# A change to a kernel

A Trainium2 kernel in raw Bass. Each change is traced through the code before it is run; then its result is given, and at the end why.

## The inputs

From the reference program:

~~~python
kernel_name = 'mk_vit_tower_d4_tok_img1024_r4_1d1927'
~~~

The reference program's inputs, by name, type and shape:

~~~text
x: float32 [16, 3, 96, 96]
L0_tok_cls_token: float32 [1, 1, 256]
L0_tok_cls_pos_embedding: float32 [1, 1, 256]
L0_tok_ln1_g: float32 [768]
L0_tok_ln1_b: float32 [768]
L0_tok_W: float32 [768, 256]
L0_tok_bias: float32 [256]
L0_tok_ln2_g: float32 [256]
L0_tok_ln2_b: float32 [256]
L0_attn_Wq: float32 [256, 256]
L0_attn_bq: float32 [256]
L0_attn_Wk: float32 [256, 256]
L0_attn_bk: float32 [256]
L0_attn_Wv: float32 [256, 256]
L0_attn_bv: float32 [256]
L0_attn_Wo: float32 [256, 256]
L0_attn_bo: float32 [256]
L0_attn_Weq: float32 [256, 256]
L0_attn_beq: float32 [256]
L0_attn_Wek: float32 [256, 256]
L0_attn_bek: float32 [256]
L0_attn_amp_w: float32 [16, 256]
L0_attn_amp_b: float32 [16]
L0_attn_ph_w: float32 [16, 256]
L0_attn_ph_b: float32 [16]
L0_attn_mix_w: float32 [16, 16, 16]
L0_attn_mix_b: float32 [16, 16]
L0_attn_ln_g: float32 [256]
L0_attn_ln_b: float32 [256]
L0_ffn_router_weight: float32 [16, 256]
L0_ffn_router_bias: float32 [16]
L0_ffn_gate_up_proj: float32 [16, 256, 512]
L0_ffn_gate_up_bias: float32 [16, 512]
L0_ffn_down_proj: float32 [16, 256, 256]
L0_ffn_down_bias: float32 [16, 256]
L1_attn_wq: float32 [2, 256, 128]
L1_attn_wk: float32 [2, 256, 128]
L1_attn_wv: float32 [2, 256, 128]
L1_attn_wo: float32 [2, 128, 256]
L1_ffn_Wr: float32 [256, 8]
L1_ffn_W1: float32 [8, 256, 352]
L1_ffn_W2: float32 [8, 256, 352]
L1_ffn_W3: float32 [8, 352, 256]
L2_attn_Wq: float32 [256, 256]
L2_attn_bq: float32 [256]
L2_attn_Wk: float32 [256, 256]
L2_attn_bk: float32 [256]
L2_attn_Wv: float32 [256, 256]
L2_attn_bv: float32 [256]
L2_attn_Wo: float32 [256, 256]
L2_attn_bo: float32 [256]
L2_ffn_w_ln1: float32 [256]
L2_ffn_w_ln2: float32 [256]
L2_ffn_W_kvd: float32 [256, 64]
L2_ffn_W_qd: float32 [256, 64]
L2_ffn_W_ku: float32 [64, 128]
L2_ffn_W_qu: float32 [64, 128]
L2_ffn_W_vu: float32 [64, 256]
L2_ffn_W_ropeq: float32 [64, 128]
L2_ffn_W_ropek: float32 [256, 128]
L2_ffn_W_o: float32 [256, 256]
L2_ffn_Wg_s: float32 [256, 256]
L2_ffn_Wu_s: float32 [256, 256]
L2_ffn_Wd_s: float32 [256, 256]
L2_ffn_Wg_r: float32 [7, 256, 256]
L2_ffn_Wu_r: float32 [7, 256, 256]
L2_ffn_Wd_r: float32 [7, 256, 256]
L2_ffn_W_router: float32 [256, 7]
L2_ffn_routing_bias: float32 [7]
L3_attn_in_proj_weight: float32 [768, 256]
L3_attn_in_proj_bias: float32 [768]
L3_attn_out_proj_weight: float32 [256, 256]
L3_attn_out_proj_bias: float32 [256]
L3_ffn_router_w: float32 [8, 256]
L3_ffn_w1: float32 [8, 256, 1024]
L3_ffn_w2: float32 [8, 1024, 256]
~~~

## The kernel

This version passes the check below. Parts that the changes do not touch are left out, as marked.

~~~python
from contextlib import ExitStack
import numpy as np
import concourse.bass as bass
from concourse import mybir
F32 = mybir.dt.float32
F32R = mybir.dt.float32r
U32 = mybir.dt.uint32
ALU = mybir.AluOpType
ACT = mybir.ActivationFunctionType
AX = mybir.AxisListType
P = 128
IMAGES, SEQ, D = 16, 37, 256
GRID, PATCH, CHANNELS = 6, 16, 3
PATCH_DIM = CHANNELS * PATCH * PATCH
TOKENS = IMAGES * SEQ
TILES = -(-TOKENS // P)
PADDED = TILES * P
# ... lines 18 to 20 left out
KT = D // P
PK = PATCH_DIM // P
HEADS, HD = 16, 16
HPT = P // HD
EPS = 1e-5
REP = 3
BLOCKS = -(-HEADS // REP)
PAIR = 64 + SEQ
L0_E, L0_TOP, L0_ALPHA, L0_LIMIT = 16, 4, 1.702, 7.0
L0_BIASES = 4
L1_E, L1_HID, L1_PAD = 8, 352, 384
L2_E = 8
L3_E, L3_FF, L3_TOP = 8, 1024, 2
CHUNK = TOKENS * L3_TOP // L3_E
# ... lines 35 to 37 left out
    at, out = 0, {}
    for name, width in parts:
# ... lines 40 to 53 left out
WEIGHT_AT, FIRST_COLS = offsets(WEIGHTS["tok"] + WEIGHTS["l0"])
# ... lines 55 to 57 left out
for layer in ("l1", "l3"):
    WEIGHT_AT.update({n: (FIRST_COLS + at, width) for n, (at, width) in offsets(WEIGHTS[layer])[0].items()})
WEIGHT_ROOM = FIRST_COLS + max(offsets(WEIGHTS[layer])[1] for layer in ("l1", "l3"))
COL_AT, COL_COLS = offsets([
    ("ln1_g", PK), ("ln1_b", PK), ("l0_bq", 2), ("l0_bk", 2), ("l0_beq", 2), ("l0_bek", 2), ("l0_bv", 2),
    ("l2_bq", 2), ("l2_bk", 2), ("w_ln1", 2), ("w_ln2", 2), ("l3_bq", 2), ("l3_bk", 2)])
ROW_AT, ROW_COLS = offsets([
# ... lines 65 to 67 left out
CONST_AT, CONST_COLS = offsets([
# ... lines 69 to 138 left out
def ordered(eng, sem, start=0):
    count = [0]
    def signal(ins):
        ins.then_inc(sem, 1)
        count[0] += 1
    def wait():
        eng.wait_ge(sem, start + count[0])
    def link(ins):
        signal(ins)
        wait()
    return link, signal, wait, count
def spread(ap, pattern, shape, **sizes):
    return ap.rearrange(pattern, **sizes).broadcast_to(shape)
# ... lines 152 to 162 left out
def build(nc, a, out):
    with ExitStack() as ctx:
        names = set()
        retired = []
        def sb(name, shape, dt=F32, where=ctx):
            return where.enter_context(nc.sbuf_tensor(name, shape, dt))
        def sem(name, where=None):
            assert name not in names
            names.add(name)
            if where is None:
                return ctx.enter_context(nc.semaphore(name))
            retired.append(nc.alloc_semaphore(name))
            return retired[-1]
# ... lines 176 to 180 left out
        w_sb = sb("w_sb", [P, WEIGHT_ROOM])
# ... lines 182 to 185 left out
        xn = sb("xn", [P, TILES, D])
# ... lines 187 to 190 left out
        def weight(name, k=KT):
            at, width = WEIGHT_AT[name]
            return w_sb[:, at:at + width].rearrange("p (k n) -> p k n", k=k)
# ... lines 194 to 196 left out
        def row(name, n=None):
            at, width = ROW_AT[name]
            return row_sb[:, at:at + (n or width)]
        def const(name):
            at, width = CONST_AT[name]
            return const_sb[:, at:at + width]
# ... lines 203 to 209 left out
        def group_stats(dve, link, signal, wait, bufs, src, tiles, s_var, rms=False, parts=1):
# ... lines 211 to 288 left out
                def _(dve):
                    vector(dve)
                @block.gpsimd
                def _(pool):
                    gpsimd(pool)
                @block.tensor
                def _(pe):
                    tensor(pe)
                @block.scalar
                def _(act):
                    scalar(act)
        def load(sp, layer):
            parts = WEIGHTS[layer]
# ... lines 302 to 313 stand in the diff
                pat_n = sb("pat_n", [P, TILES, PATCH_DIM], where=st)
                pat_fm = sb("pat_fm", [P, PK, PADDED], where=st)
                fixed = sb("tok_fixed", [P, TILES, D], where=st)
                s_pat = [sem(f"tok_pat{t}") for t in range(TILES)]
                s_chain, s_var, s_rstd, s_normed, s_turned, s_fm, s_fm_v, s_mm, s_fix, s_var2, s_rstd2, s_gain = (
                    sem(f"tok_{n}") for n in ("chain", "var", "rstd", "normed", "turned", "fm", "fm_v", "mm", "fix",
# ... lines 320 to 322 left out
                with nc.Block() as block:
                    @block.sync
                    def _(sp):
                        for t in range(TILES):
                            sp.dma_start(pat[:, t, :], a["patches"][:, t * PATCH_DIM:(t + 1) * PATCH_DIM])\
                                .then_inc(s_pat[t], 16)
                        load(sp, "l0")
# ... lines 330 to 335 stand in the diff
                            .then_inc(loaded["ident"], 16)
                        act.dma_start(col_sb[:, :], a["cols"]).then_inc(loaded["cols"], 16)
                        load(act, "tok")
# ... lines 339 to 473 left out
        def by_image(sp, v_rep, copies, s_vrep, parts):
            src = v_dram[0:TOKENS, :].rearrange("(b j) d -> j b d", j=SEQ)
            for part, (b0, b1) in enumerate(parts):
                for q in range(copies):
                    for j0, j1 in ((0, WIDE), (WIDE, SEQ)):
                        sp.dma_start(v_rep[q * SEQ + j0:q * SEQ + j1, b0:b1, :], src[j0:j1, b0:b1, :])\
                            .then_inc(s_vrep[part], 16)
# ... lines 481 to 496 left out
        def attend(tag, placed, later, ctx_fm, q_fm, k_fm, eq_fm=None, ek_fm=None, mask=None, mask_op=None, scale=1.0):
# ... lines 498 to 505 left out
            with ExitStack() as st:
# ... lines 507 to 521 left out
                with nc.Block() as block:
                    @block.sync
                    def _(sp):
                        place(sp, later)
# ... lines 526 to 628 left out
                    def _(dve):
# ... lines 630 to 634 left out
                        for n in range(pairs + 2):
# ... lines 636 to 652 left out
                            if 0 <= n - 2:
# ... lines 654 to 658 left out
                                    dve.wait_ge(s_ct, e - 1)
# ... lines 660 to 666 stand in the diff
            slots = 2 if both else 4
# ... lines 668 to 672 left out
            with ExitStack() as st:
# ... lines 674 to 682 left out
                with nc.Block() as block:
# ... lines 684 to 708 left out
                    def _(dve):
# ... lines 710 to 729 left out
                        for i, ((_, _, dst, bias, _, _), half) in enumerate(units):
# ... lines 731 to 742 left out
                            elif slot % 2:
# ... lines 744 to 747 left out
                                else:
                                    dve.tensor_scalar(dst, src, bias, None, ALU.add).then_inc(s_free[slot], 1)
# ... lines 750 to 755 stand in the diff
                                if slot % 2 == 0:
                                    act.wait_ge(s_unit, i + 1)
                                    act.activation(dst[:, c0:c0 + HALF], ps[:, slot, 0:HALF], ACT.Identity,
                                                   bias=0.0 if bias is None else bias).then_inc(s_free[slot], 1)
                                other_stage("act", act, i)
                        if swap:
                            for i in range(len(units)):
# ... lines 763 to 766 left out
                                for low, high in ((0, 64), (64, 0)):
                                    act.activation(swapped[low:low + 64, i % 2, :], ps[high:high + 64, slot, 0:HALF],
                                                   ACT.Copy).then_inc(s_swap, 1)
                    @block.gpsimd
                    def _(pool):
                        for p in pads:
# ... lines 773 to 778 stand in the diff
                                pool.wait_ge(s_t, i + 1)
                                pool.wait_ge(s_free[i % slots], i // slots + 1)
                                pool.tensor_tensor(dst[:, c0:c0 + HALF], t1[:, i % RING, :], t2[:, i % RING, :],
                                                   ALU.add).then_inc(s_sum, 1)
                        for i in range(len(units)):
# ... lines 784 to 789 stand in the diff
                                sp.dma_start(v_dram[t * P:(t + 1) * P, :], v_tm[:, t, :]).then_inc(s_vd, 16)
                            sp.wait_ge(s_vd, 16 * TILES)
                        other_stage("sp", sp, 0)
                        if then is not None:
                            then(sp)
        def plain(w_name, dst, bias=None):
            w = weight(w_name)
            return [([(w[:, k, m * P:(m + 1) * P], x_fm[:, k, :]) for k in range(KT)], None, dst[:, m, :],
# ... lines 798 to 804 stand in the diff
                s_mm, s_add, s_bias, s_var, s_rstd, s_off = (
                    sem(f"{tag}_{n}", st) for n in ("omm", "oadd", "obias", "ovar", "orstd", "ooff"))
                with nc.Block() as block:
                    @block.tensor
                    def _(pe):
                        for t in range(TILES):
                            for k in range(KT):
                                mm = pe.matmul(ps[:, 4 + t // 2, (t % 2) * D:(t % 2 + 1) * D],
                                               ctx_fm[:, k, t * P:(t + 1) * P],
                                               weight(w_name)[:, k, :], start=(k == 0), stop=(k == KT - 1))
                            if t % 2 or t == TILES - 1:
                                mm.then_inc(s_mm, 1)
                        tensor(pe)
                    @block.scalar
                    def _(act):
                        scalar(act)
                    @block.gpsimd
                    def _(pool):
                        if bias is not None:
                            for t in range(TILES):
                                pool.tensor_tensor(target[:, t, :], target[:, t, :], bias, ALU.add)\
                                    .then_inc(s_bias, 1)
                        if affine is not None:
                            for t in range(TILES):
                                pool.tensor_tensor(h[:, t, :], h[:, t, :], affine[1], ALU.add).then_inc(s_off, 1)
                        if two:
                            for g, tiles in enumerate(GROUPS):
                                pool.wait_ge(s_var, g + 1)
                                group_power(pool, stat_bufs["affine"], tiles, False, s_rstd)
                        gpsimd(pool)
                    @block.vector
                    def _(dve):
# ... lines 837 to 864 left out
                        def first(g):
                            affine_first(dve, link, signal, wait, target, s_mm, s_var,
                                         None if affine is None else affine[0], value, g)
# ... lines 868 to 878 stand in the diff
            amp = sb("mix_amp", [P, TILES, HEADS], where=st)
# ... lines 880 to 887 left out
            def tensor(pe, i):
# ... lines 889 to 895 left out
                if 0 <= t < TILES:
                    if t >= 3:
                        pe.wait_ge(s_sup, t - 2)
                    for k in range(KT):
                        mm = pe.matmul(ps[:, 5 + t % 3, k * D:(k + 1) * D], v_fm[:, k, t * P:(t + 1) * P],
# ... lines 901 to 906 stand in the diff
                    act.activation(ph[:, :, :], ap_[:, :, HEADS:], ACT.Tanh).then_inc(s_act, 1)
# ... lines 908 to 910 left out
            def vector(dve, i):
# ... lines 912 to 929 left out
                if 0 <= t < TILES:
# ... lines 931 to 936 left out
                    dve.tensor_tensor(
                        sup[:, t % 2, :, :, :, :].rearrange("p k i h d -> p (k i h) d"),
                        bank.rearrange("p (n d) -> p n d", d=HD),
# ... lines 940 to 945 stand in the diff
                    for j in range(2):
# ... lines 947 to 1101 left out
                    def _(sp):
                        place(sp, (1, 2))
                    @block.gpsimd
                    def _(pool):
                        def step(n, u, r, has):
                            if not has(n):
                                return
                            if has(n - 2):
                                pool.wait_ge(s_scores, n - 1)
                            for c in range(ON_POOL):
                                block_diagonal(pool, n, u, c).then_inc(s_kbd, 1)
                        pipeline(pool, groups, 0, step)
# ... lines 1114 to 1222 left out
        def latents(tag, lat, terms, prepare):
            with ExitStack() as st:
                s_mm, s_cp = sem(f"{tag}_mm", st), sem(f"{tag}_cp", st)
                with nc.Block() as block:
                    @block.tensor
                    def _(pe):
                        pe.wait_ge(loaded["mla"], 16)
                        for half in range(2):
                            for k, (w, src) in enumerate(terms):
                                mm = pe.matmul(ps[:, half, 0:HALF], w, src[:, half * HALF:(half + 1) * HALF],
                                               start=(k == 0), stop=(k == KT - 1))
                            mm.then_inc(s_mm, 1)
                    @block.scalar
                    def _(act):
                        for half in range(2):
                            act.wait_ge(s_mm, half + 1)
                            act.activation(lat[:, half * HALF:(half + 1) * HALF], ps[:, half, 0:HALF], ACT.Copy)\
                                .then_inc(s_cp, 1)
                    @block.gpsimd
# ... lines 1242 to 1258 stand in the diff
            rank = sb(f"{tag}_rank", [P, TILES, E], where=st)
            shape = [P, TILES, E, E]
            other, own = (spread(score, pattern, shape, o=1) for pattern in ("p t (o e) -> p t o e", "p t (e o) -> p t e o"))
            earlier = spread(const(f"earlier{E}"), "p (t e f) -> p t e f", shape, t=1, f=E)
            signal(dve.tensor_tensor(above[:, :, :, :], other, own, ALU.is_gt))
            link(dve.tensor_tensor(same[:, :, :, :], other, own, ALU.is_equal))
            link(dve.tensor_tensor(same[:, :, :, :], same[:, :, :, :], earlier, ALU.mult))
            link(dve.tensor_tensor(above[:, :, :, :], above[:, :, :, :], same[:, :, :, :], ALU.add))
            link(dve.tensor_reduce(rank[:, :, :], above[:, :, :, :], AX.X, ALU.add))
            return rank
        def router_of(tag, st, E, top, router, bias, gates, kind):
            lg = sb(f"{tag}_lg", [P, TILES, E], where=st)
            red = sb(f"{tag}_red", [P, TILES], where=st)
            s_mm, s_chain, s_raw, s_exp, s_fronts, s_gates = (
                sem(f"{tag}_r{n}", st) for n in ("mm", "chain", "raw", "exp", "fronts", "gates"))
            red3 = spread(red[:, :], "p (t o) -> p t o", [P, TILES, E], o=1)
            width = router.shape[2]
            many = E == 16
            if many:
                fronts = [sb(f"{tag}_front{i}", [P, TILES, 2 * E], where=st) for i in range(3)]
# ... lines 1279 to 1284 stand in the diff
                for t in range(TILES):
                    for k in range(KT):
                        mm = pe.matmul(ps[:, 7, t * width:(t + 1) * width], x_fm[:, k, t * P:(t + 1) * P],
# ... lines 1288 to 1309 left out
            def weigh(dve):
                link = order["link"]
                dve.wait_ge(s_exp, 1)
                if kind == "softmax":
                    link(dve.tensor_reduce(red[:, :], score, AX.X, ALU.add))
                    link(dve.reciprocal(red[:, :], red[:, :]))
                    link(dve.tensor_tensor(score, score, red3, ALU.mult))
# ... lines 1317 to 1325 stand in the diff
                    if t < TILES - 1:
                        signal(ins)
# ... lines 1328 to 1330 left out
                signal(dve.tensor_tensor(fronts[2][:, :, E:], score, limit, ALU.is_equal))
                signal(dve.tensor_tensor(fronts[0][:, :, E:], score, limit, ALU.is_equal))
# ... lines 1333 to 1341 stand in the diff
                    shift, src, dst = 2 * shift, dst, src
                count, equal = src[:, :, E:], fronts[2][:, :, E:]
                link(dve.tensor_tensor(count, count, spread(number[:, :], "p (t o) -> p t o", [P, TILES, E], o=1),
                                       ALU.add))
# ... lines 1346 to 1387 stand in the diff
                        def step(n, u, r, has):
                            if has(n - 2):
                                sp.wait_ge(s_wlo, n * 2 - 1)
                                if clipped:
# ... lines 1392 to 1408 stand in the diff
                        for part in (hid_hi, hid_lo):
                            pool.memset(part[:, :, :, TOKENS:].bitcast(F32), 0.0).then_inc(s_pads, 1)
# ... lines 1411 to 1426 left out
                    def _(pe):
# ... lines 1428 to 1439 left out
                        def step(n, u, r, has):
# ... lines 1441 to 1474 left out
                            if has(n - 1):
# ... lines 1476 to 1480 left out
                                for b in range(3):
# ... lines 1482 to 1489 left out
                                    mm.then_inc(s_down, 1)
# ... lines 1491 to 1493 left out
                    def _(act):
                        def up_high(n, u, r, has):
# ... lines 1496 to 1502 stand in the diff
                        def down_high(n, u, has):
# ... lines 1504 to 1510 stand in the diff
                        act.preload_act_table(ACT.Silu)
                        def step(n, u, r, has):
                            if has(n) and not (isinstance(n, int) and n == 0):
# ... lines 1514 to 1517 left out
                                def high(j):
                                    m, half, slot = j // 2, j % 2, j % 2
                                    act.wait_ge(s_hid, e * units + (j + 1))
                                    act.activation(hid_hi[:, v, m, half * HALF:(half + 1) * HALF], hid[:, slot, :],
                                                   ACT.Copy).then_inc(s_hhi, 1)
# ... lines 1523 to 1542 left out
                            if down_b is not None and isinstance(n, int) and n in (2, 3):
                                c0, c1 = ((0, 512), (512, PADDED))[n - 2]
                                act.wait_ge(s_gt, n - 1)
                                act.activation(gate_fm[:, c0:c1], ps[0:E, 7, 0:c1 - c0], ACT.Copy).then_inc(s_gfm, 1)
# ... lines 1547 to 1549 left out
                    def _(dve):
                        for k in range(KT):
                            dve.wait_ge(s_xhi, k + 1)
# ... lines 1553 to 1558 stand in the diff
                                    m, slot = j // 2, j % 2
                                    g = n * units + j
                                    dve.wait_ge(s_silu, g + 1)
                                    if has(n - 1) or j >= 2:
                                        dve.wait_ge(s_hlo, g - 1)
                                    if clipped:
                                        dve.wait_ge(s_clip, g + 1)
# ... lines 1566 to 1571 left out
                                for j in range(units):
                                    m, slot = j // 2, j % 2
                                    g = n * units + j
                                    if clipped:
# ... lines 1576 to 1583 left out
                                        dve.wait_ge(s_upb, g + 1)
                                        dve.tensor_scalar(up_sb[:, slot, :], up_sb[:, slot, :], L0_LIMIT, -L0_LIMIT,
                                                          ALU.min, ALU.max).then_inc(s_clip, 1)
                                        if j:
                                            hidden(j - 1)
                                        if j == units - 1:
# ... lines 1590 to 1612 stand in the diff
                            if has(n - 1) and has(n):
                                for b in range(3):
                                    add(n, b, has)
                            if down_b is not None and isinstance(n, int) and 3 <= n < 6:
                                dve.wait_ge(s_db, n - 2)
                                dve.wait_ge(s_acc, 3 * n)
# ... lines 1619 to 1622 left out
                        def add(n, b, has=lambda m: True):
# ... lines 1624 to 1626 left out
                            for t in range(*GROUPS[b]):
                                ins = dve.scalar_tensor_tensor(
# ... lines 1629 to 1639 left out
        def chunked_experts():
# ... lines 1641 to 1644 left out
            MT = L3_FF // P
            with ExitStack() as st:
# ... lines 1647 to 1686 left out
                with nc.Block() as block:
# ... lines 1688 to 1903 left out
                    def _(pool):
# ... lines 1905 to 1916 left out
                        for n in range(E + 2):
                            if n >= 2:
                                e = n - 2
                                pool.wait_ge(s_ytm, e + 1)
                                for q in range(2):
                                    pool.indirect_dma_start(
                                        y_dram, bass.IndirectOffsetOnAxis(ap=rows_u[:, e, 1, q:q + 1], axis=0),
# ... lines 1924 to 1931 stand in the diff
            placed = placed_values("l0a", st)
# ... lines 1933 to 1939 stand in the diff
                        pads=(q_fm[:, :, TOKENS:], eq_fm[:, :, TOKENS:], ek_fm[:, :, TOKENS:], v_fm[:, :, TOKENS:]), between=mixing,
# ... lines 1941 to 1956 stand in the diff
            for w, dst in (("l1_q", q_fm), ("l1_k", k_fm)):
                for terms, _, d, _, _, _ in plain(w, dst):
# ... lines 1959 to 1974 stand in the diff
            k_fm, ctx_fm = (sb(f"l2_{n}", [P, KT, PADDED], where=st) for n in ("k_fm", "ctx_fm"))
# ... lines 1976 to 1982 stand in the diff
            lat = sb("mla_lat_fm", [P, PADDED], where=st)
            q_fm = sb("mla_q_fm", [P, KT, Q_COLS], where=st)
            k_fm, ctx_fm = (sb(f"mla_{n}", [P, KT, PADDED], where=st) for n in ("k_fm", "ctx_fm"))
# ... lines 1986 to 1990 left out
            for m in range(KT):
# ... lines 1992 to 1994 left out
                jobs.append(([(one["k_lat"][:, f], lat)] + [(weight("mla_k")[:, k, f], x_fm[:, k, :]) for k in range(KT)],
                             [(weight("mla_krot")[:, k, f], x_fm[:, k, :]) for k in range(KT)], k_fm[:, m, :], None,
                             const("cos2"), const("sin2")))
# ... lines 1998 to 2009 stand in the diff
            q_fm = sb("l3_q_fm", [P, KT, Q_COLS], where=st)
            k_fm, ctx_fm = (sb(f"l3_{n}", [P, KT, PADDED], where=st) for n in ("k_fm", "ctx_fm"))
            placed = placed_across(st)
            project("l3p", "l3", plain("l3_q", q_fm, "l3_bq") + plain("l3_k", k_fm, "l3_bk"), value_terms("l3_v"),
# ... lines 2014 to 2020 stand in the diff
    return np.ascontiguousarray(w.reshape(-1, P, w.shape[1]).transpose(1, 0, 2)).reshape(P, -1)
# ... lines 2022 to 2024 left out
def under(w, above=0, total=P):
# ... lines 2026 to 2101 left out
    def experts(*parts):
        return np.ascontiguousarray(np.concatenate(
            [p.reshape(p.shape[0], -1, P, p.shape[2]).transpose(0, 2, 1, 3).reshape(p.shape[0], P, -1)
             for p in parts], 2))
# ... lines 2106 to 2135 left out
~~~

## The check

Each version is built for the chip and then run in the instruction-level simulator with its race detector on. The run must end, and the outputs must be finite and agree with the reference within bounds. A version can fail by a data race, a semaphore race, a deadlock, NaN or inf, wrong values, a read of memory that it has not written, or a refusal by the build. The simulator fills memory that was never written with NaN and refuses most reads of bytes that still belong to an earlier tile.

## Change 1, to the kernel above

~~~diff
--- before.py
+++ after.py
@@ -302,12 +302,13 @@
             to, at = WEIGHT_AT[parts[0][0]][0], WEIGHT_FROM[parts[0][0]][0]
             width = sum(WEIGHT_FROM[parts[-1][0]]) - at
             sp.dma_start(w_sb[:, to:to + width], a["weights"][:, at:at + width]).then_inc(loaded[layer], 16)
-        def load_next(layers):
-            with nc.Block() as block:
-                @block.sync
-                def _(sp):
-                    for layer in layers:
-                        load(sp, layer)
+        l0_width, l1_width, l3_width = 3 * KT * D, 2 * KT * L1_PAD + L1_PAD // P * D, 4096
+        expert_w = sb("expert_w", [P, 2, 4096])
+        s_w = [sem("expert_w0"), sem("expert_w1")]
+        fetched = [0, 0]
+        def fetch(sp, name, width, e, u):
+            sp.dma_start(expert_w[:, u, 0:width], a[name][bass.ds(e, 1), :, :].rearrange("e p n -> p (e n)"))\
+                .then_inc(s_w[u], 16)
         def tokens():
             with ExitStack() as st:
                 pat = sb("pat", [P, TILES, PATCH_DIM], where=st)
@@ -330,6 +331,8 @@
                         sp.dma_start(row_sb[:, FIRST_ROW:], a["rows"][:, FIRST_ROW:]
                                      .broadcast_to([P, ROW_COLS - FIRST_ROW])).then_inc(loaded["rows"], 16)
                         load(sp, "l1")
+                        for u in range(2):
+                            fetch(sp, "l0_experts", l0_width + L0_BIASES, u, u)
                     @block.scalar
                     def _(act):
                         act.dma_start(const_sb[:, 0:FIRST_CONST], a["consts"][:, 0:FIRST_CONST])\
@@ -660,7 +663,8 @@
                                 dve.tensor_tensor(ctx_tm[0:PAIR, e % 2, :, :], out3[:, :, 0:HD],
                                                   spread(recip[0:PAIR, e % 2, :], "p (h o) -> p h o",
                                                          [PAIR, HEADS, HD], o=1), ALU.mult).then_inc(s_ctx, 1)
-        def project(tag, layer, jobs, v_terms, v_bias=None, v_tm=None, pads=(), between=None, prepare=None, then=None):
+        def project(tag, layer, jobs, v_terms, v_bias=None, v_tm=None, pads=(), between=None, prepare=None, then=None, split=None,
+                    layers=()):
             rot = jobs[0][1] is not None
             swap = jobs[0][1] == "swap"
             both = rot and not swap
@@ -750,6 +754,8 @@
                             other_stage("dve", dve, i)
                     @block.scalar
                     def _(act):
+                        if split is not None:
+                            split[-2](act)
                         if not rot:
                             for i, ((_, _, dst, bias, _, _), half) in enumerate(units):
                                 slot, c0 = i % slots, half * HALF
@@ -773,6 +779,8 @@
                             pool.memset(p, 0.0).then_inc(s_pads, 1)
                         if prepare is not None:
                             prepare(pool)
+                        if split is not None:
+                            split[-1](pool)
                         if rot:
                             for i, ((_, _, dst, _, _, _), half) in enumerate(units):
                                 c0 = half * HALF
@@ -784,6 +792,8 @@
                             other_stage("pool", pool, i)
                     @block.sync
                     def _(sp):
+                        for name in layers:
+                            load(sp, name)
                         if own_v:
                             for t in range(TILES):
                                 sp.wait_ge(s_vout, t + 1)
@@ -798,7 +808,7 @@
                      None if bias is None else col(bias, m), None, None) for m in range(KT)]
         def value_terms(w_name):
             return [(weight(w_name)[:, k, :], x_fm[:, k, :]) for k in range(KT)]
-        def project_out(tag, ctx_fm, w_name, bias, target, norm_args, prefetch=None, affine=None, to=None):
+        def project_out(tag, ctx_fm, w_name, bias, target, norm_args, affine=None, to=None):
             two = affine is not None or to is not None
             vector, gpsimd, tensor, scalar = norm_parts(*norm_args)
             with ExitStack() as st:
@@ -868,11 +878,7 @@
                         if two:
                             first(0)
                         vector(dve, ready)
-                    if prefetch is not None:
-                        @block.sync
-                        def _(sp):
-                            prefetch(sp)
-        def mix_values(st, v_fm, v_tm):
+        def mix_values(st, v_fm, v_tm, split):
             PI = 3.1415925
             FIRST = 7
             ap_ = sb("mix_ap", [P, TILES, 2 * HEADS], where=st)
@@ -901,6 +907,8 @@
                                        weight("l0_mix")[:, k, :], start=True, stop=True)
                     mm.then_inc(s_mm, 1)
             def scalar(act, i):
+                if i == 6:
+                    split[-2](act)
                 if i == 4:
                     act.wait_ge(s_chain, 1)
                     act.activation(amp[:, :, :], ap_[:, :, 0:HEADS], ACT.Sigmoid).then_inc(s_act, 1)
@@ -940,6 +948,8 @@
                         spread(coef[:, t, :, :, :].rearrange("p k i h -> p (k i h)"), "p (n o) -> p n o",
                                [P, 2 * HEADS, HD], o=1), ALU.mult).then_inc(s_sup, 1)
             def gpsimd(pool, i):
+                if i == 6:
+                    split[-1](pool)
                 t = i - FIRST - 1
                 if 0 <= t < TILES:
                     pool.wait_ge(s_sup, t + 1)
@@ -1242,17 +1252,6 @@
                     def _(pool):
                         pool.memset(lat[:, TOKENS:], 0.0).then_inc(s_cp, 1)
                         prepare(pool)
-        expert_w = sb("expert_w", [P, 2, 4096])
-        s_w = [sem("expert_w0"), sem("expert_w1")]
-        fetched = [0, 0]
-        def fetch(sp, name, width, e, u):
-            sp.dma_start(expert_w[:, u, 0:width], a[name][bass.ds(e, 1), :, :].rearrange("e p n -> p (e n)"))\
-                .then_inc(s_w[u], 16)
-        def fetch_first(name, width):
-            def run(sp):
-                for e in range(2):
-                    fetch(sp, name, width, e, e)
-            return run
         def ranks(tag, st, link, signal, dve, score, E):
             above = sb(f"{tag}_above", [P, TILES, E, E], where=st)
             same = sb(f"{tag}_same", [P, TILES, E, E], where=st)
@@ -1279,6 +1278,10 @@
                 best = sb(f"{tag}_best", [P, TILES, 8], where=st)
                 above = sb(f"{tag}_above", [P, TILES, E], where=st)
                 number = sb(f"{tag}_number", [P, TILES], where=st)
+            else:
+                higher = sb(f"{tag}_higher", [P, TILES, E, E], where=st)
+                same = sb(f"{tag}_same", [P, TILES, E, E], where=st)
+                rank = sb(f"{tag}_rank", [P, TILES, E], where=st)
             score = lg[:, :, :]
             order = {}
             def logits(pe):
@@ -1317,9 +1320,11 @@
             def compare(dve):
                 link, signal = order["link"], order["signal"]
                 if not many:
-                    rank = ranks(tag, st, link, signal, dve, score, E)
-                    link(dve.tensor_scalar(rank[:, :, :], rank[:, :, :], float(top), None, ALU.is_lt))
-                    order["chosen"] = rank
+                    shape = [P, TILES, E, E]
+                    other = spread(score, "p t (o e) -> p t o e", shape, o=1)
+                    own = spread(score, "p t (e o) -> p t e o", shape, o=1)
+                    signal(dve.tensor_tensor(higher[:, :, :, :], other, own, ALU.is_gt))
+                    link(dve.tensor_tensor(same[:, :, :, :], other, own, ALU.is_equal))
                     return
                 for t in range(TILES):
                     ins = dve.max(best[:, t, :], score[:, t, :])
@@ -1333,9 +1338,13 @@
                 link(dve.tensor_tensor(above[:, :, :], score, limit, ALU.is_gt))
                 signal(dve.tensor_reduce(number[:, :], above[:, :, :], AX.X, ALU.add))
             def break_ties(dve):
+                link = order["link"]
                 if not many:
+                    earlier = spread(const(f"earlier{E}"), "p (t e f) -> p t e f", [P, TILES, E, E], t=1, f=E)
+                    link(dve.tensor_tensor(same[:, :, :, :], same[:, :, :, :], earlier, ALU.mult))
+                    link(dve.tensor_tensor(higher[:, :, :, :], higher[:, :, :, :], same[:, :, :, :], ALU.add))
+                    link(dve.tensor_reduce(rank[:, :, :], higher[:, :, :, :], AX.X, ALU.add))
                     return
-                link = order["link"]
                 shift, src, dst = 1, fronts[0], fronts[1]
                 while shift < E:
                     link(dve.tensor_tensor(dst[:, :, E:], src[:, :, E:], src[:, :, E - shift:2 * E - shift], ALU.add))
@@ -1346,42 +1355,64 @@
                 link(dve.scalar_tensor_tensor(out=equal, in0=count, scalar=float(top), in1=equal, op0=ALU.is_le,
                                               op1=ALU.mult))
                 link(dve.tensor_tensor(above[:, :, :], above[:, :, :], equal, ALU.add))
-                order["chosen"] = above
             def gate(dve):
                 link = order["link"]
-                link(dve.tensor_tensor(gates, order["chosen"][:, :, :], score, ALU.mult))
+                if many:
+                    link(dve.tensor_tensor(gates, above[:, :, :], score, ALU.mult))
+                else:
+                    link(dve.tensor_scalar(rank[:, :, :], rank[:, :, :], float(top), None, ALU.is_lt))
+                    link(dve.tensor_tensor(gates, rank[:, :, :], score, ALU.mult))
                 if kind == "sigmoid":
                     link(dve.tensor_reduce(red[:, :], gates, AX.X, ALU.add))
                     link(dve.reciprocal(red[:, :], red[:, :]))
                     link(dve.tensor_tensor(gates, gates, red3, ALU.mult))
                 dve.sem_inc(s_gates, 1)
             return logits, clear, squash, (raw, weigh, compare, break_ties, gate), s_gates
-        def experts(tag, w_in, E, mt, gates, routing, clipped=False, down_b=None, residual=None, shared=None):
+        def first_split(tag, mt, where, clipped=False):
+            up = 2 * KT * mt * P
+            up_hi, up_lo = (sb(f"{tag}_up0_{n}", [P, up], F32R, where=where) for n in ("hi", "lo"))
+            bias_sb = sb(f"{tag}_bias_sb", [P, 2, L0_BIASES], where=where) if clipped else None
+            s_whi, s_wlo, s_bias = (sem(f"{tag}_{n}", where) for n in ("whi", "wlo", "bias"))
+            ready = (1 + fetched[0]) * 16
+            def high(act):
+                act.wait_ge(s_w[0], ready)
+                act.activation(up_hi[:, :], expert_w[:, 0, 0:up], ACT.Copy).then_inc(s_whi, 1)
+                if clipped:
+                    at = up + mt * D
+                    act.activation(bias_sb[:, 0, :], expert_w[:, 0, at:at + L0_BIASES], ACT.Copy).then_inc(s_bias, 1)
+            def low(pool):
+                pool.wait_ge(s_whi, 1)
+                pool.tensor_tensor(up_lo[:, :], expert_w[:, 0, 0:up], up_hi[:, :].bitcast(F32), ALU.subtract)\
+                    .then_inc(s_wlo, 1)
+            return up_hi, up_lo, bias_sb, s_whi, s_wlo, s_bias, high, low
+        def experts(tag, w_in, E, mt, gates, routing, split, clipped=False, down_b=None, residual=None, shared=None,
+                    following=None):
             units = 2 * mt
             up_w, down_w = KT * mt * P, mt * D
             width = 2 * up_w + down_w
+            up_hi0, up_lo0, bias_sb, s_whi, s_wlo, s_bias, _, _ = split
             fetch_w = width + (L0_BIASES if clipped else 0)
             base = list(fetched)
             early = 6 if down_b is not None else 2
             with ExitStack() as st:
                 x_hi, x_lo = (sb(f"{tag}_x_{n}", [P, KT, PADDED], F32R, where=st) for n in ("hi", "lo"))
-                up_hi, up_lo = (sb(f"{tag}_up_{n}", [P, 2, 2 * up_w], F32R, where=st) for n in ("hi", "lo"))
+                up_hi1, up_lo1 = (sb(f"{tag}_up1_{n}", [P, 2 * up_w], F32R, where=st) for n in ("hi", "lo"))
+                up_hi, up_lo = (up_hi0, up_hi1), (up_lo0, up_lo1)
                 down_hi, down_lo = (sb(f"{tag}_down_{n}", [P, 2, down_w], F32R, where=st) for n in ("hi", "lo"))
                 hid_hi, hid_lo = (sb(f"{tag}_hid_{n}", [P, 2, mt, PADDED], F32R, where=st) for n in ("hi", "lo"))
-                bias_sb = sb(f"{tag}_bias_sb", [P, 2, L0_BIASES], where=st) if clipped else None
                 gate_sb, up_sb, hid = (sb(f"{tag}_{n}", [P, 2, HALF], where=st) for n in ("gate_sb", "up_sb", "hid"))
                 gate_fm = sb(f"{tag}_gate_fm", [E, PADDED], where=st) if down_b is not None else None
                 factor = sb(f"{tag}_factor", [P, TILES, E], where=st) if clipped else gates
-                (s_pads, s_whi, s_wlo, s_up, s_gate, s_upb, s_clip, s_silu, s_hid, s_hhi, s_hlo, s_down, s_acc, s_gt,
-                 s_gfm, s_db, s_dbadd, s_xhi, s_xlo, s_scaled, s_bias, s_sum) = (
-                    sem(f"{tag}_{n}", st) for n in ("pads", "whi", "wlo", "up", "gate", "upb", "clip", "silu", "hid",
+                (s_pads, s_up, s_gate, s_upb, s_clip, s_silu, s_hid, s_hhi, s_hlo, s_down, s_acc, s_gt,
+                 s_gfm, s_db, s_dbadd, s_xhi, s_xlo, s_scaled, s_sum) = (
+                    sem(f"{tag}_{n}", st) for n in ("pads", "up", "gate", "upb", "clip", "silu", "hid",
                                                     "hhi", "hlo", "down", "acc", "gt", "gfm", "db", "dbadd", "xhi",
-                                                    "xlo", "scaled", "bias", "sum"))
+                                                    "xlo", "scaled", "sum"))
                 logits, clear_fronts, squash, (raw, weigh, compare, break_ties, gate), s_gates = routing(st)
                 vector, gpsimd, tensor, scalar = norm_parts(h, xn)
                 def wa(part, u, which, k, m):
                     at = which * up_w + k * mt * P + m * P
-                    return part[:, u, at:at + P]
+                    return part[u][:, at:at + P]
                 with nc.Block() as block:
                     @block.sync
                     def _(sp):
@@ -1392,17 +1423,23 @@
                                     sp.wait_ge(s_bias, n)
                                 fetch(sp, w_in, fetch_w, n, u)
                         pipeline(sp, E, 0, step)
+                        if following is not None:
+                            name, next_width = following
+                            for u in range(2):
+                                sp.wait_ge(s_wlo, 2 * E - 1 + u)
+                                if clipped:
+                                    sp.wait_ge(s_bias, E - 1 + u)
+                                fetch(sp, name, next_width, u, u)
                     @block.gpsimd
                     def _(pool):
                         def up_low(n, u):
-                            pool.wait_ge(s_whi, 1 if isinstance(n, int) and n == 0 else 2 * n)
-                            pool.tensor_tensor(up_lo[:, u, :], expert_w[:, u, 0:2 * up_w], up_hi[:, u, :].bitcast(F32),
+                            pool.wait_ge(s_whi, 2 * n)
+                            pool.tensor_tensor(up_lo[u][:, :], expert_w[:, u, 0:2 * up_w], up_hi[u][:, :].bitcast(F32),
                                                ALU.subtract).then_inc(s_wlo, 1)
                         def down_low(n, u, E_last):
                             pool.wait_ge(s_whi, n * 2 + (2 if E_last else 3))
                             pool.tensor_tensor(down_lo[:, u, :], expert_w[:, u, 2 * up_w:width],
                                                down_hi[:, u, :].bitcast(F32), ALU.subtract).then_inc(s_wlo, 1)
-                        up_low(0, 0)
                         clear_fronts(pool)
                         if shared is not None:
                             pool.memset(shared, 1.0).then_inc(s_pads, 1)
@@ -1496,7 +1533,7 @@
                             act.wait_ge(s_w[u], (r + (1 + base[u])) * 16)
                             if has(n - 2):
                                 act.wait_ge(s_up, (n - 1) * units)
-                            act.activation(up_hi[:, u, :], expert_w[:, u, 0:2 * up_w], ACT.Copy).then_inc(s_whi, 1)
+                            act.activation(up_hi[u][:, :], expert_w[:, u, 0:2 * up_w], ACT.Copy).then_inc(s_whi, 1)
                             if clipped:
                                 act.activation(bias_sb[:, u, :], expert_w[:, u, width:width + L0_BIASES], ACT.Copy)\
                                     .then_inc(s_bias, 1)
@@ -1504,7 +1541,6 @@
                             if has(n - 2):
                                 act.wait_ge(s_down, n * 3 - 3)
                             act.activation(down_hi[:, u, :], expert_w[:, u, 2 * up_w:width], ACT.Copy).then_inc(s_whi, 1)
-                        up_high(0, 0, 0, lambda m: m == 0)
                         for k in range(KT):
                             act.activation(x_hi[:, k, :], x_fm[:, k, :], ACT.Copy).then_inc(s_xhi, 1)
                         squash(act)
@@ -1553,6 +1589,14 @@
                             dve.tensor_tensor(x_lo[:, k, :], x_fm[:, k, :], x_hi[:, k, :].bitcast(F32), ALU.subtract)\
                                 .then_inc(s_xlo, 1)
                         raw(dve)
+                        if clipped:
+                            weigh(dve)
+                            compare(dve)
+                            break_ties(dve)
+                            gate(dve)
+                            dve.tensor_scalar(factor[:, :, :], gates[:, :, :], 1.0 / L0_ALPHA, None, ALU.mult)\
+                                .then_inc(s_scaled, 1)
+                            dve.wait_ge(s_scaled, 1)
                         def step(n, u, r, has):
                             if has(n):
                                 def hidden(j):
@@ -1590,23 +1634,21 @@
                                             hidden(j)
                                     else:
                                         hidden(j)
-                                    if isinstance(n, int) and n == 0:
-                                        if j == 1:
+                                    if not clipped and isinstance(n, int) and n == 0:
+                                        if j == units - 4:
                                             weigh(dve)
-                                        if j == 2:
+                                        if j == units - 3:
                                             compare(dve)
-                                        if j == 3:
+                                        if j == units - 2:
                                             break_ties(dve)
-                            if isinstance(n, int) and n == 0:
-                                gate(dve)
-                                if clipped:
-                                    dve.tensor_scalar(factor[:, :, :], gates[:, :, :], 1.0 / L0_ALPHA, None, ALU.mult)\
-                                        .then_inc(s_scaled, 1)
-                                    dve.wait_ge(s_scaled, 1)
+                                        if j == units - 1:
+                                            gate(dve)
+                                    if residual is not None and isinstance(n, int) and n == 1:
+                                        for t in range(j, TILES if j == units - 1 else j + 1):
+                                            dve.tensor_tensor(h[:, t, :], h[:, t, :], residual[:, t, :], ALU.add)\
+                                                .then_inc(s_sum, 1)
+                            if isinstance(n, int) and n == 1:
                                 if residual is not None:
-                                    for t in range(TILES):
-                                        dve.tensor_tensor(h[:, t, :], h[:, t, :], residual[:, t, :], ALU.add)\
-                                            .then_inc(s_sum, 1)
                                     dve.wait_ge(s_sum, TILES)
                                 if shared is not None:
                                     dve.wait_ge(s_pads, 1)
@@ -1924,8 +1966,9 @@
                                         y_tm[:, e % 2, q, :], None).then_inc(s_y[e % 2], 16)
                             if n + 2 < E:
                                 bring(n + 2)
-        l0_width, l1_width, l3_width = 3 * KT * D, 2 * KT * L1_PAD + L1_PAD // P * D, 4096
         tokens()
+        st_l = ExitStack()
+        split = first_split("l0e", 2, st_l, clipped=True)
         with ExitStack() as st:
             q_fm, eq_fm, ek_fm = (sb(f"l0_{n}", [P, KT, Q_COLS], where=st) for n in ("q_fm", "eq_fm", "ek_fm"))
             k_fm = sb("l0_k_fm", [P, KT, PADDED], where=st)
@@ -1933,7 +1976,7 @@
             with ExitStack() as st2:
                 v_fm = sb("l0_v_fm", [P, KT, PADDED], where=st2)
                 v_tm = sb("l0_v_tm", [P, TILES, D], where=st2)
-                mixing = mix_values(st2, v_fm, v_tm)
+                mixing = mix_values(st2, v_fm, v_tm, split)
                 project("l0p", "l0", plain("l0_v", v_fm, "l0_bv") + plain("l0_q", q_fm, "l0_bq")
                         + plain("l0_k", k_fm, "l0_bk") + plain("l0_eq", eq_fm, "l0_beq")
                         + plain("l0_ek", ek_fm, "l0_bek"), value_terms("l0_v"), row("l0_bv"), v_tm,
@@ -1941,16 +1984,18 @@
                         prepare=placed[3])
             ctx_fm = sb("l0_ctx_fm", [P, KT, PADDED], where=st)
             attend("l0a", placed, range(HEADS), ctx_fm, q_fm, k_fm, eq_fm, ek_fm, mask=const("decay"), scale=0.25)
-            project_out("l0o", ctx_fm, "l0_o", row("l0_bo"), xn, (h, xn),
-                        fetch_first("l0_experts", l0_width + L0_BIASES), affine=(row("l0_ln_g"), row("l0_ln_b")))
+            project_out("l0o", ctx_fm, "l0_o", row("l0_bo"), xn, (h, xn), affine=(row("l0_ln_g"), row("l0_ln_b")))
         with ExitStack() as st:
             gates = sb("l0_gates", [P, TILES, L0_E], where=st)
             at = WEIGHT_AT["l0_down_b"][0]
             experts("l0e", "l0_experts", L0_E, 2, gates,
                     lambda st: router_of("l0", st, L0_E, L0_TOP, weight("l0_router"), row("l0_rb"), gates[:, :, :],
-                                         "softmax"), clipped=True, down_b=w_sb[0:L0_E, at:at + D])
+                                         "softmax"), split, clipped=True, down_b=w_sb[0:L0_E, at:at + D],
+                    following=("l1_experts", l1_width))
+        st_l.close()
         recycle()
-        load_next(("l2", "mla"))
+        st_l = ExitStack()
+        split = first_split("l1e", L1_PAD // P, st_l)
         with ExitStack() as st:
             q_fm, k_fm, ctx_fm = (sb(f"l1_{n}", [P, KT, PADDED], where=st) for n in ("q_fm", "k_fm", "ctx_fm"))
             jobs = []
@@ -1959,16 +2004,19 @@
                     jobs.append((terms, "swap", d, None, const("cos1"), const("sin1")))
             v_img, s_vimg = sb("l1_v_img", [P, IMAGES, D], where=st), sem("l1_vimg", st)
             project("l1p", "l1", jobs, value_terms("l1_v"), pads=(q_fm[:, :, TOKENS:], ctx_fm[:, :, TOKENS:]),
-                    then=lambda sp: by_image(sp, v_img, 1, (s_vimg,), ((0, IMAGES),)))
+                    then=lambda sp: by_image(sp, v_img, 1, (s_vimg,), ((0, IMAGES),)), split=split,
+                    layers=("l2", "mla"))
             attend_wide((v_img, s_vimg), ctx_fm, q_fm, k_fm, 1.0 / P)
-            project_out("l1o", ctx_fm, "l1_o", None, h, (h, xn), fetch_first("l1_experts", l1_width))
+            project_out("l1o", ctx_fm, "l1_o", None, h, (h, xn))
         with ExitStack() as st:
             gates = sb("l1_gates", [P, TILES, L1_E], where=st)
             experts("l1e", "l1_experts", L1_E, L1_PAD // P, gates,
-                    lambda st: router_of("l1", st, L1_E, 2, weight("l1_router"), None, gates[:, :, :], "softmax"))
+                    lambda st: router_of("l1", st, L1_E, 2, weight("l1_router"), None, gates[:, :, :], "softmax"),
+                    split, following=("l2_experts", l0_width))
+        st_l.close()
         recycle()
-        load_next(("l3",))
         st0 = ExitStack()
+        split = first_split("l2e", 2, st0)
         x0n = sb("mla_x0n", [P, TILES, D], where=st0)
         with ExitStack() as st:
             q_fm = sb("l2_q_fm", [P, KT, Q_COLS], where=st)
@@ -1976,7 +2024,7 @@
             placed = placed_values("l2a", st)
             project("l2p", "l2", plain("l2_q", q_fm, "l2_bq") + plain("l2_k", k_fm, "l2_bk"), value_terms("l2_v"),
                     row("l2_bv"), pads=(q_fm[:, :, TOKENS:],), prepare=placed[3],
-                    then=lambda sp: placed[4](sp, range(HPT)))
+                    then=lambda sp: placed[4](sp, range(HPT)), split=split, layers=("l3",))
             attend("l2a", placed, range(HPT, HEADS), ctx_fm, q_fm, k_fm, mask=const("sparse"), mask_op=ALU.mult, scale=0.25)
             project_out("l2o", ctx_fm, "l2_o", row("l2_bo"), h, (xn, x0n, True, "w_ln1"), to=xn)
         with ExitStack() as st:
@@ -1998,12 +2046,12 @@
             project("mlap", "mla", jobs, [(one["v"], lat)], pads=(q_fm[:, :, TOKENS:],),
                     then=lambda sp: placed[4](sp, range(HPT)))
             attend("mlaa", placed, range(HPT, HEADS), ctx_fm, q_fm, k_fm, mask=const("causal"), mask_op=ALU.add, scale=0.25)
-            project_out("mlao", ctx_fm, "mla_o", None, xn, (xn, x0n, True, "w_ln2"),
-                        fetch_first("l2_experts", l0_width))
+            project_out("mlao", ctx_fm, "mla_o", None, xn, (xn, x0n, True, "w_ln2"))
             gates = sb("l2_gates", [P, TILES, L2_E], where=st)
             experts("l2e", "l2_experts", L2_E, 2, gates,
                     lambda st: router_of("l2", st, L2_E - 1, 2, weight("mla_router"), row("mla_rb", 7),
-                                         gates[:, :, 1:], "sigmoid"), residual=xn, shared=gates[:, :, 0:1])
+                                         gates[:, :, 1:], "sigmoid"), split,
+                    following=("l3_experts", l3_width), residual=xn, shared=gates[:, :, 0:1])
         st0.close()
         recycle()
         with ExitStack() as st:
@@ -2014,7 +2062,7 @@
                     row("l3_bv"), pads=(q_fm[:, :, TOKENS:], k_fm[:, :, TOKENS:], ctx_fm[:, :, TOKENS:]),
                     prepare=placed[3], then=lambda sp: placed[4](sp, (0,)))
             attend_across(placed, ctx_fm, q_fm, k_fm, 0.25)
-            project_out("l3o", ctx_fm, "l3_o", row("l3_bo"), h, (h, xn), fetch_first("l3_experts", l3_width))
+            project_out("l3o", ctx_fm, "l3_o", row("l3_bo"), h, (h, xn))
         chunked_experts()
 def rows_of(w):
     w = np.asarray(w)
~~~

### Trace

**Step 1. Hunks in order.**
- 302: `load_next` removed; `expert_w`, `s_w`, `fetched`, `fetch` and the widths move up.
- 330: `tokens` fetches l0 experts 0 and 1 on sync.
- 660, 750, 773, 784: `project` gains `split` (act, pool) and `layers` (sync loads).
- 798, 868: `project_out` loses `prefetch`.
- 901, 940: `mix_values` runs the split at `i == 6`.
- 1242: old fetch code and `fetch_first` removed.
- 1279 to 1346: small-router scratch hoisted (`higher`, `same`, `rank`); `compare`, `break_ties`, `gate` re-cut.
- 1346 on: `first_split`; `experts` takes `split` and `following`; `up_hi`/`up_lo` become pairs of tensors.
- 1392, 1496, 1504: trailing fetches; `up_low(0, 0)` and `up_high(0, ...)` removed.
- 1553, 1590: routing moved on DVE; residual moved to n = 1.
- 1924 to 2014: call sites, with `st_l` and `st0`.

**Step 2. Widths and the moved buffer.** `expert_w` was created in the build body before the `tokens()` call, so it coexisted with the token buffers already. l0: `3 * 2 * 256` = 1536. `experts` computes up_w = 2·2·128 = 512, down_w = 512, width 1536. l1: 2·2·384 + 3·256 = 2304, against up_w 768 and width 1536 + 768 = 2304. l3 is 4096, the whole slot. All fit.

**Step 3. Can the l0 split read before its bytes land?** `tokens` issues one fetch per slot, so `s_w[0]` reaches 16 when everything has landed; the Trainium skill's DMA page says that only the full 16 means this. `ready = (1 + fetched[0]) * 16` = 16. `high` copies columns 0:1024, then the bias at 1024 + 512 = 1536, four columns. The fetch is 1540 wide, so the bias is covered. `low` waits `s_whi` 1 before it reads `up_hi`. The tuple ends in `high, low`, so `[-2]` and `[-1]` name the right functions.

**Step 4. Is i = 6 reached?** l0p has five `plain` lists of two jobs, two halves each: 20 units. Act calls `other_stage("act", act, i)` inside its unit loop; pool has `for i in range(len(units))` before its call. The body of `other_stage` is left out. Stages i == 4 and i = 8 to 12 go through the same functions. The l0 `project` call gets no `split`, so there is one split, not two.

**Step 5. Counts entering `experts`.** Old order of `s_whi`: U0 = 1, U1 = 2, D0 = 3, U2 = 4, D1 = 5. This agrees with `up_low` waiting 2n and `down_low` waiting 2n + 3. U0 is now made earlier, on the same semaphore, since `experts` unpacks `s_whi, s_wlo, s_bias` from `split`. Later values are unchanged. The special 1 for n = 0 in `up_low` goes with its call. For n = 1 the wait is 2, for n = 15 it is 30. Expert 2 writes `up_hi[0]` after `s_up >= units`, which means that expert 0 has been consumed. Slots index a tuple now; `s_w[u]` already required `u` to be a Python integer.

**Step 6. Does `following` overwrite bytes still read?** `s_wlo` for D_n is 2n + 3, and 2E for the last. With E = 16, slot 0 held expert 14: D14 = 31, and the wait is 2·16 − 1 + 0 = 31. Slot 1 held expert 15: D15 = 32, wait 32. Each low part waited for its high part, so both readers of the weights are finished. The bias of expert 14 is `s_bias` count 15 and of expert 15 count 16; the waits are 15 and 16. For E = 8 the waits are 15 and 16, with D6 = 15 and D7 = 16. No reader of the slot remains.

**Step 7. `ready` for later layers.** `first_split("l1e")` runs after `experts` returns. The update of `fetched` is left out; act waits `(r + (1 + base[u])) * 16`, so the update must count E/2 per slot. Then ready is 9·16 = 144, and the following fetch takes `s_w[0]` from 128 to 144. For l2 it is 13·16 = 208. `s_w` is made without `where`, so it is not among the retired semaphores. The split semaphores are retired, and each set is made after the preceding `recycle()` with its users before the next one. For l3 the fetches now come from l2e and are two in number, as `fetch_first` made them.

**Step 8. Weight loads inside `project`.** l1p loads l2 and mla. The placement line for these is left out; l1 and l3 are placed at `FIRST_COLS + at`. l0's users, `l0_down_b` included, ended with l0e's block, and l1p reads the l1 region. l2p loads l3 over l1's region after l1e. l2p itself reads l2, whose load was issued one layer earlier. Sync issues these before its `s_vout` waits, and nothing that sync waits for needs sync to run first. No cycle.

**Step 9. Could act or pool hang at the head of l1p and l2p?** Act waits only on a DMA issued in an earlier block. Pool waits on act. Neither needs PE or DVE. The rest of the block starts later but starts.

**Step 10. Router chain on DVE.** In the small case `signal(higher)` then `link(same)`: the link waits for the whole count, so both are complete before `break_ties` multiplies `same`. Then `higher` plus `same`, the reduction into `rank`, `is_lt` and the product are each linked. The VectorE page warns that a same-engine read after write is not safe without a wait; every dependent pair here has one. `const(f"earlier{E}")` with E = 7 or 8 was already read by `ranks`. In the sixteen-expert case `number` is only signalled, but the first link in `break_ties` waits for it, and `gate` reads `above` after its link.

**Step 11. Routing moved before the loop for l0.** `weigh` waits `s_exp`, made by `squash(act)`, which act runs after the two `x_hi` copies and before its steps. DVE has done `raw` already. The place of `logits` in PE's left-out lines is unchanged. Pool's `clear_fronts` now comes first. Nothing in that chain depends on DVE's step 0. `factor` follows a linked `gate`.

**Step 12. Stages for l1 and l2.** l1 has 6 units: weigh, compare, break_ties, gate at j = 2, 3, 4, 5. l2 has 4: j = 0, 1, 2, 3. All four run once at n = 0, before the first `add` at n = 1.

**Step 13. Does the residual miss its slot?** It needs n = 1 to be an integer; `early` is 2 for l2, though the body of `pipeline` is left out. j = 0, 1, 2 take t = 0, 1, 2, and j = 3 takes `range(3, 5)`: five increments. `wait_ge(s_sum, TILES)` is 5, and it stands before `if has(n - 1) and has(n)`, whose adds then touch `h`. The shared gate's `s_pads` wait stands there too, before its first use.

**Step 14. Space.** The split pair adds 2·1024·4 = 8 KiB in the l0 and l2 attention phases and 12 KiB in l1. In `experts` the total does not grow, since `up_hi1`/`up_lo1` are halves. Several attention allocations are left out, so the total cannot be formed. `st_l` opens before `st` and closes after it; `st0` likewise, so closing order nests.

**Step 15. Weighing.** No printed line leads to a race, hang or wrong value. The riskiest new access is the trailing fetch into `expert_w`, closed by `sp.wait_ge(s_wlo, 2 * E - 1 + u)` with the bias wait. What remains open is space in the attention phases, the left-out bodies of `pipeline` and `other_stage`, the left-out update of `fetched` and the left-out placement of l2 and mla. The forecast is that the version will pass; a refusal for space would be the next likeliest result.

Verdict before the run: it passes the check (chance of passing: 80 in 100).

### Result

The version passed the check. It also gave the right result on a Trainium2 chip.

## Why change 1 passed

A near version failed with a data race:

~~~text
RaceCondition: Single-core race (core 0)
WRITE(expert_w) without proper synchronization with prior op READ(expert_w) which is Pool instruction #175, but this WRITE is only synchronized with Pool instructions through #174. The current op is SDMA packets on HWDGE queue of SP (qSPDynamicHW) engines 0,1,2,3,4,5,6,7,8,9,10,11,12,13,14,15 (#61 on engine 0).
Prior Instruction I-1555 :  PL TensorTensor wait:S[l0e_whi]>=R[Pool_tmp_1552] out=[dt.float32r@l0e_down_lo_set:[[1024, 128], [1, 512]]] in=[dt.float32@expert_w_set+1024:[[8192, 128], [1, 512]], dt.float32@l0e_down_hi_set:[[1024, 128], [1, 512]]] op=AluOpType.subtract  update:S[l0e_wlo]++1
[cut]
~~~

From that version to this one:

~~~diff
--- before.py
+++ after.py
@@ -1427,5 +1427,5 @@
                             name, next_width = following
                             for u in range(2):
-                                sp.wait_ge(s_wlo, 2 * (E - 1 + u))
+                                sp.wait_ge(s_wlo, 2 * E - 1 + u)
                                 if clipped:
                                     sp.wait_ge(s_bias, E - 1 + u)
~~~

The easiest place to break is the trailing fetch of the next layer's first two experts, which overwrites `expert_w` while Pool may still be reading the last experts' down weights. On `s_wlo`, U0 is 1, U1 is 2 and D0 is 3. After that D_n is 2n + 3, except that the last D is 2E. With E = 16 the end runs U15 = 30, D14 = 31, D15 = 32. Slot 0 last held expert 14, so its fetch must see 31; slot 1 must see 32. `sp.wait_ge(s_wlo, 2 * E - 1 + u)` gives exactly these. ACT's reads are covered too, because each low part first waits for its high part. The bias copies are covered by `sp.wait_ge(s_bias, E - 1 + u)`, 15 and 16.

The near version waits `2 * (E - 1 + u)`: 30 for slot 0, 32 for slot 1. Only slot 0 is one short. Its message names that read: I-1555 reads `expert_w_set+1024`, 512 wide, the slot 0 down part, writes `l0e_down_lo`, and is Pool #175 where the write is ordered only through #174. That this is D14 is likely; the message gives no expert number. The rule, that an overwriting DMA must be ordered after the last reader, here by a wait for that reader's increment, comes from the counts in the code and from the message.

The trace in hindsight. The forecast was right. Step 6 decided it: it derived D14 = 31 and D15 = 32 and matched them to the waits, the very count that the near version misses by one in slot 0. Recounted: widths 1536 and 2304, `ready` 16, 144 and 208, router stages j = 2 to 5 and 0 to 3, residual 1 + 1 + 1 + 2 = 5.

Step 4 rested on the left-out `other_stage`, step 7 on the left-out update of `fetched`, step 8 on the left-out placement of l2 and mla, step 13 on the left-out `pipeline`. The pass settles the doubt over space in the attention phases, and shows no fault from those unseen bodies in the simulator; the chip run gave the right result as well.

To carry over. When a prefetch is moved to the tail of a pipelined loop, list the semaphore's increments in issue order through the last trips and check, per slot, that the wait reaches at least the count of that slot's last reader; the irregular last increment can leave one slot right and the other one short.
